# A change to a kernel

A Trainium2 kernel in Tile for eight cores. Each change is traced through the code before it is run; then its result is given, and at the end why.

## The inputs

From the reference program:

~~~python
kernel_name = 'mk_xattn_seq_d2_seqx_r2_433d2f'
~~~

The reference program's inputs, by name, type and shape, before any split over the cores:

~~~text
x: bfloat16 [4, 1024, 512]
ctx_1024: bfloat16 [4, 1024, 512]
L0_xattn_Wq1: bfloat16 [16, 512, 32]
L0_xattn_Wk1: bfloat16 [16, 512, 32]
L0_xattn_Wv1: bfloat16 [16, 512, 32]
L0_xattn_Wq2: bfloat16 [16, 512, 32]
L0_xattn_Wk2: bfloat16 [16, 512, 32]
L0_xattn_Wv2: bfloat16 [16, 512, 32]
L0_xattn_ln1_g: bfloat16 [512]
L0_xattn_ln1_b: bfloat16 [512]
L0_xattn_ln2_g: bfloat16 [512]
L0_xattn_ln2_b: bfloat16 [512]
L0_xattn_ln3_g: bfloat16 [512]
L0_xattn_ln3_b: bfloat16 [512]
L0_xattn_fc1_w: bfloat16 [512, 512]
L0_xattn_fc1_b: bfloat16 [512]
L0_xattn_fc2_w: bfloat16 [512, 512]
L0_xattn_fc2_b: bfloat16 [512]
~~~

## The kernel

This version passes the check below.

~~~python
import numpy as np
import ml_dtypes
import concourse.bass as bass
import concourse.tile as tile
from concourse import mybir
from concourse.masks import make_identity
from concourse.libnrt import PhysicalAddress, get_dma_mask_from_physical, logical_to_physical_core_id
from concourse.kernels.custom_comms.operand import DstId, remote_transfer
BF = mybir.dt.bfloat16
F32 = mybir.dt.float32
ALU = mybir.AluOpType
ACTF = mybir.ActivationFunctionType
AX = mybir.AxisListType
H, D, DK, S, B = 16, 512, 32, 1024, 4
EPS = 1e-5
NPT = 12
PVLAG = 7
GROUPS = [list(range(8))]
SCALE = 1.0 / np.sqrt(32.0)
SAFE_LO, SAFE_HI = 1e-25, 1e30
def input_shard_spec():
    four = (("core_a", "core_b"), None, None)
    return {"x": four, "ctx_1024": four}
def _consts():
    p = np.arange(128)
    a = p % 64
    i = np.arange(64)
    diag = np.zeros((2, 128, 2, 2, 64), np.float32)
    tidx = np.zeros((2, 128, 8), np.float32)
    tq = np.zeros((2, 128, 2, 4), np.float32)
    tkey = np.zeros((3, S), np.float32)
    for c in range(2):
        off = np.where(p < 64, c, 1 - c)
        tidx[c] = 128 * np.arange(8)[None, :] + 2 * a[:, None] + off[:, None]
        for qs in range(2):
            qoff = c if qs == 0 else 1 - c
            diag[c, :, qs] = ((2 * a + off)[:, None] <= (2 * i + qoff)[None, :])[:, None]
            tq[c, :, qs] = 256 * np.arange(4)[None, :] + 2 * p[:, None] + qoff
        tkey[c] = tidx[c].T.reshape(-1)
    tidx2 = np.zeros((128, 8), np.float32)
    for cp in range(2):
        for m in range(4):
            tidx2[:, cp * 4 + m] = 256 * m + 2 * p + cp
    tkey[2] = tidx2.T.reshape(-1)
    return diag.astype(ml_dtypes.bfloat16), tidx, tidx2, tkey, tq
def kernel(tc, ins, outs):
    nc = tc.nc
    x, ctx = ins["x"], ins["ctx_1024"]
    W = {k: ins["L0_xattn_" + k] for k in (
        "Wq1", "Wk1", "Wv1", "Wq2", "Wk2", "Wv2", "ln1_g", "ln1_b", "ln2_g", "ln2_b",
        "ln3_g", "ln3_b", "fc1_w", "fc1_b", "fc2_w", "fc2_b")}
    out = outs[0]
    pid = nc.partition_id()
    par = nc.snap(pid % 2)
    npar = nc.snap(1 - par)
    bat = nc.snap(pid // 2)
    diag_np, tidx_np, tidx2_np, tkey_np, tq_np = _consts()
    diag_d = nc.inline_tensor(diag_np, name="diagc")
    tidx_d = nc.inline_tensor(tidx_np, name="tidxc")
    tidx2_d = nc.inline_tensor(tidx2_np, name="tidx2c")
    tkey_d = nc.inline_tensor(tkey_np, name="tkeyc")
    tq_d = nc.inline_tensor(tq_np, name="tqc")
    from contextlib import ExitStack
    PE, ACT, DVE, POOL = (mybir.EngineType.PE, mybir.EngineType.Activation,
                          mybir.EngineType.DVE, mybir.EngineType.Pool)
    with ExitStack() as es:
        cp = es.enter_context(tc.tile_pool(name="const", bufs=1))
        big = es.enter_context(tc.tile_pool(name="big", bufs=1))
        stg = es.enter_context(tc.tile_pool(name="stg", bufs=3))
        ptp = es.enter_context(tc.tile_pool(name="pt", bufs=NPT))
        wk = es.enter_context(tc.tile_pool(name="wk", bufs=2))
        sm = es.enter_context(tc.tile_pool(name="sm", bufs=3))
        psp = es.enter_context(tc.tile_pool(name="ps", bufs=1, space=bass.MemoryType.PSUM))
        es.enter_context(tc.manual_schedule(engines={PE, ACT, DVE, POOL, mybir.EngineType.SP}))
        def bank(b, shape, dtype=F32):
            two = int(np.prod(shape[1:])) * (2 if dtype == BF else 4) > 2048
            return psp.tile(shape, dtype, name="bk%d%s" % (b, "w" if two else ""), offset=2048 * b)
        def pair_exchange(moves):
            dsts = [d for d, _ in moves]
            with tc.collective(replica_groups=GROUPS, shared_outs=dsts, sems=2) as cc:
                passed = cc.remote_sem_update_broadcast(cc.sems[1]).ins
                n = 0
                for arm in tc.SwitchCoreId([POOL], n=128):
                    to = logical_to_physical_core_id(arm.logical ^ 1, arm.node_id_4, trn_type="TRN2")
                    mask = get_dma_mask_from_physical(arm.pa.phys, to)
                    pa = PhysicalAddress.from_phys(to)
                    n = len(moves) * bin(mask).count("1")
                    for d, s in moves:
                        cc.remote_dma_fused([remote_transfer(
                            dst_ids=[DstId(rid=pa.rid, pnc=pa.pnc)], dma_engine_mask=mask,
                            remote_sem=cc.sems[0].sem, src=s, dst=d)])
                cc.wait_inc(cc.sems[0], n, acquire=dsts)
                cc.wait_inc(cc.sems[1], passed.remote_sem_inc(), acquire=dsts)
        x_sb = big.tile([128, 8, D], BF, name="x_sb", tag="A")
        xv = x[0].rearrange("(j p two) d -> two p j d", p=64, two=2)
        for j in range(0, 8, 4):
            nc.sync.dma_start(out=x_sb[0:64, j:j + 4, :], in_=xv[bass.ds(par, 1)].squeeze(0)[:, j:j + 4])
            nc.scalar.dma_start(out=x_sb[64:128, j:j + 4, :], in_=xv[bass.ds(npar, 1)].squeeze(0)[:, j:j + 4])
        def load_half(name, eng, pool, dst=None, which=None):
            t = pool.tile([128, 8, 4, DK], BF, name="wst" if pool is stg else "w_" + name) if dst is None else dst
            wv = W[name].rearrange("(c h) (p j) k -> c p h (j k)", c=2, p=128)
            eng.dma_start(out=t[:].rearrange("p h j k -> p h (j k)") if dst is None else t,
                          in_=wv[bass.ds(par if which is None else which, 1)].squeeze(0))
            return t
        def relayout(dst, src, eng=None):
            (eng or nc.vector).tensor_copy(dst.rearrange("p j (h k) -> p h j k", k=DK), src)
        wk1n = load_half("Wk1", nc.sync, stg)
        wq1n = load_half("Wq1", nc.scalar, stg)
        wv1 = load_half("Wv1", nc.sync, big)
        x0T = cp.tile([128, 4], BF, name="x0T")
        nc.scalar.dma_start(out=x0T[:], in_=x[0, 0].rearrange("(p j) -> p j", p=128))
        diag = cp.tile([128, 2, 128], BF, name="diag")
        nc.scalar.dma_start(out=diag[:], in_=diag_d[bass.ds(par, 1)].squeeze(0).rearrange("p q a i -> p q (a i)"))
        tidx = cp.tile([128, 8], F32, name="tidx")
        nc.scalar.dma_start(out=tidx[:], in_=tidx_d[bass.ds(par, 1)].squeeze(0))
        ctx_sb = big.tile([128, 2, 4, D], BF, name="ctx_sb")
        cv = ctx[0].rearrange("(m p two) d -> two p m d", p=128, two=2)
        for c in range(2):
            nc.sync.dma_start(out=ctx_sb[:, c], in_=cv[c])
        xo = big.tile([128, 4, D], BF, name="xo")
        xov = x[0].rearrange("(m p two) d -> two p m d", p=128, two=2)
        wk2n = load_half("Wk2", nc.sync, stg)
        wv2 = load_half("Wv2", nc.sync, big)
        nc.sync.dma_start(out=xo[:], in_=xov[bass.ds(par, 1)].squeeze(0))
        wq2n = stg.tile([128, 16, 4, DK], BF, name="wst")
        load_half("Wq2", nc.sync, None, wq2n[:, 0:8].rearrange("p h j k -> p h (j k)"), par)
        load_half("Wq2", nc.sync, None, wq2n[:, 8:16].rearrange("p h j k -> p h (j k)"), npar)
        fcn = []
        for nme in ("fc1_w", "fc2_w"):
            t = stg.tile([128, 4, D], BF, name="wst")
            nc.sync.dma_start(out=t[:], in_=W[nme].rearrange("(c p) i -> p c i", p=128))
            fcn.append(t)
        tidx2 = cp.tile([128, 8], F32, name="tidx2")
        nc.sync.dma_start(out=tidx2[:], in_=tidx2_d[:, :])
        cols = cp.tile([128, 5, 4], BF, name="cols")
        for i, (nme, pat) in enumerate((("fc1_b", "(c p) -> p c"), ("ln2_g", "(c p) -> p c"), ("ln2_b", "(c p) -> p c"),
                                        ("ln3_g", "(p c) -> p c"), ("ln3_b", "(p c) -> p c"))):
            nc.sync.dma_start(out=cols[:, i, :], in_=W[nme].rearrange(pat, p=128))
        bc = {}
        for nme in ("ln1_g", "ln1_b", "ln2_g", "ln2_b", "fc2_b", "ln3_g", "ln3_b"):
            t = cp.tile([128, D], BF, name="bc_" + nme)
            nc.sync.dma_start(out=t[:], in_=W[nme][:].partition_broadcast(128))
            bc[nme] = t
        ident = cp.tile([128, 128], BF, name="ident")
        make_identity(nc, ident[:])
        ones = cp.tile([128, 128], BF, name="ones")
        nc.vector.memset(ones[:], 1.0)
        mhalf = cp.tile([128, 1], F32, name="mhalf")
        nc.vector.memset(mhalf[:], -0.5)
        colf = cp.tile([128, 5, 4], F32, name="colf")
        def vcopy(o, i):
            nc.vector.tensor_copy(o, i)
        def acopy(o, i):
            nc.scalar.copy(o, i)
        K1T = big.tile([128, 2, S], BF, name="K1T")
        Q1T = big.tile([128, 2, 2, 512], BF, name="Q1T")
        V1 = big.tile([128, 8, 8, 33], BF, name="V1")
        xT = big.tile([128, 4, S], BF, name="xT", tag="E")
        wk1 = big.tile([128, 4, 256], BF, name="wk1")
        wq1 = big.tile([128, 4, 256], BF, name="wq1")
        wk2 = big.tile([128, 4, 256], BF, name="wk2")
        wq2 = big.tile([128, 4, 512], BF, name="wq2")
        ctxT = big.tile([128, 4, S], BF, name="ctxT")
        V2 = [big.tile([128, 8, 8, 33], BF, name="V2_%d" % i) for i in range(2)]
        lens = cp.tile([128, 2, H], F32, name="lens")
        dnx = [0]
        def dn(shape, dtype=F32):
            dnx[0] ^= 1
            return bank(6 + dnx[0], shape, dtype)
        def qcols(k, qs):
            return xT[:, k, :].rearrange("p (j two i) -> p j two i", two=2, i=64)[:, :, qs, :]
        def projT(dst, w, chunk, rhs_of_k, cpy, b=None):
            ps = dn([128, 512]) if b is None else bank(b, [128, 512])
            for k in range(4):
                nc.tensor.matmul(ps[:], w[:, k, 128 * chunk:128 * chunk + 128], rhs_of_k(k),
                                 start=(k == 0), stop=(k == 3))
            cpy(dst, ps[:])
        def k1_half(chunk, half, cpy=vcopy, b=None):
            projT(K1T[:, chunk, half * 512:(half + 1) * 512], wk1, chunk,
                  lambda k: xT[:, k, half * 512:(half + 1) * 512], cpy, b)
        def q1_part(chunk, qs, part, cpy=vcopy, b=None):
            ps = dn([128, 256]) if b is None else bank(b, [128, 256])
            for k in range(4):
                v = xT[:, k, :].rearrange("p (j two i) -> p j two i", two=2, i=64)
                nc.tensor.matmul(ps[:], wq1[:, k, 128 * chunk:128 * chunk + 128], v[:, 4 * part:4 * part + 4, qs, :],
                                 start=(k == 0), stop=(k == 3))
            cpy(Q1T[:, qs, chunk, 256 * part:256 * part + 256], ps[:])
        def q1_set(chunk, qs, cpy=vcopy, b=None):
            projT(Q1T[:, qs, chunk, :], wq1, chunk, lambda k: qcols(k, qs), cpy, b)
        def vproj2(dst, w, src, t, cpy=vcopy, b=None):
            ps = dn([128, 2, 256]) if b is None else bank(b, [128, 2, 256])
            for i in range(2):
                for k in range(4):
                    nc.tensor.matmul(ps[:, i, :], src[:, k, (t + i) * 128:(t + i + 1) * 128], w[:, :, k, :],
                                     start=(k == 0), stop=(k == 3))
            cpy(dst[:, t:t + 2, :, 0:32], ps[:].rearrange("p t (h k) -> p t h k", k=32))
        def block_q0(q0, name, n):
            bd = cp.tile([128, n, 4], BF, name="bd_" + name)
            nc.vector.memset(bd[:], 0.0)
            for j in range(4):
                vcopy(bd[32 * j:32 * j + 32, :, j], q0[32 * j:32 * j + 32, :])
            return bd
        def row0_energy(ps, kt, bd, n):
            for t in range(8):
                for ch in range(n):
                    nc.tensor.matmul(ps[:, t, 4 * ch:4 * ch + 4], kt(ch)[:, t * 128:(t + 1) * 128],
                                     bd[:, ch, :], start=True, stop=True)
        def row0_count(ps, n, m1):
            nz = sm.tile([128, 8, H], F32, name="nz")[:, :, 0:n]
            nc.vector.tensor_scalar(nz, ps[:], 0.0, None, op0=ALU.not_equal)
            if m1 is not None:
                nc.vector.tensor_tensor(nz, nz, m1.unsqueeze(2).broadcast_to([128, 8, n]), op=ALU.mult)
            cnt = sm.tile([128, H], F32, name="cnt")[:, 0:n]
            nc.vector.tensor_reduce(cnt, nz.rearrange("p t h -> p h t"), axis=AX.X, op=ALU.add)
            cntb = sm.tile([128, H], BF, name="cntb")[:, 0:n]
            vcopy(cntb, cnt)
            return cntb
        def allsum(cntb, n, b=None):
            pl = dn([128, n]) if b is None else bank(b, [128, n])
            nc.tensor.matmul(pl[:], ones[:], cntb, start=True, stop=True)
            return pl
        def len_mask(pl, n, tix, ln):
            vcopy(ln, pl[:])
            vm = sm.tile([128, 8, H], F32, name="vm")[:, :, 0:n]
            nc.vector.tensor_tensor(vm, tix[:].unsqueeze(2).broadcast_to([128, 8, n]),
                                    ln.unsqueeze(1).broadcast_to([128, 8, n]), op=ALU.is_lt)
            return vm
        def mask_v(V, vm, h0, n, eng):
            eng.tensor_tensor(V[:, :, h0:h0 + n, :], V[:, :, h0:h0 + n, :],
                              vm.unsqueeze(3).broadcast_to([128, 8, n, 33]), op=ALU.mult)
        nc.gpsimd.memset(V1[:, :, :, 32], 1.0)
        nc.gpsimd.memset(V2[0][:, :, :, 32], 1.0)
        def x_tile(j, cpy):
            ps = bank((6, 7, 4, 5)[j % 4], [128, 4, 128], BF)
            for k in range(4):
                nc.tensor.transpose(ps[:, k, :], x_sb[:, j, k::4], ident[:])
            cpy(xT[:, :, j * 128:(j + 1) * 128], ps[:])
        for j in range(4):
            x_tile(j, acopy if j % 2 else vcopy)
        relayout(wk1[:], wk1n)
        relayout(wq1[:], wq1n)
        for j in range(4, 6):
            x_tile(j, acopy)
        k1_half(0, 0, acopy, 6)
        q1_part(0, 1, 0, vcopy, 7)
        k1_half(1, 0, acopy, 0)
        q1_part(1, 1, 0, vcopy, 1)
        for j in range(6, 8):
            x_tile(j, acopy if j == 6 else vcopy)
        q0ps = bank(5, [128, 2])
        q0 = cp.tile([128, 2], BF, name="q0")
        m0 = cp.tile([128, 4], F32, name="m0")
        def phase1_gen():
            for t in range(0, 8, 2):
                vproj2(V1, wv1, xT, t, vcopy)
                yield
                if t == 2:
                    for ch in range(2):
                        for k in range(4):
                            nc.tensor.matmul(q0ps[:, ch:ch + 1], wq1[:, k, 128 * ch:128 * ch + 128], x0T[:, k:k + 1],
                                             start=(k == 0), stop=(k == 3))
                    vcopy(q0[:], q0ps[:])
                    bd1 = block_q0(q0, "q1", 2)
            k1_half(0, 1)
            yield
            k1_half(1, 1)
            yield
            q1_part(0, 0, 0)
            q1_part(1, 0, 0)
            yield
            ps = dn([128, 8, 8])
            row0_energy(ps, lambda ch: K1T[:, ch], bd1, 2)
            cb = row0_count(ps, 8, None)
            yield
            q1_part(0, 1, 1)
            q1_part(1, 1, 1)
            pl = allsum(cb, 8)
            vm = len_mask(pl, 8, tidx, lens[:, 0, 0:8])
            for h0 in (0, 4):
                mask_v(V1, vm[:, :, h0:h0 + 4], h0, 4, nc.vector)
            yield
            q1_part(0, 0, 1)
            q1_part(1, 0, 1)
            yield
            for k in range(4):
                ps = dn([128, S], BF)
                for j in range(8):
                    nc.tensor.transpose(ps[:, j * 128:(j + 1) * 128], ctx_sb[:, j // 4, j % 4, k::4], ident[:])
                (acopy if k % 2 else vcopy)(ctxT[:, k, :], ps[:])
                if k == 1:
                    relayout(wk2[:], wk2n)
                if k == 3:
                    relayout(wq2[:], wq2n[:])
                    vcopy(colf[:], cols[:])
                yield
            for ch in range(2):
                for half in range(2):
                    projT(K2T[0][:, ch, half * 512:(half + 1) * 512], wk2, ch,
                          lambda k: ctxT[:, k, half * 512:(half + 1) * 512], acopy if half else vcopy)
                    yield
            for t in range(0, 8, 2):
                vproj2(V2[0], wv2, ctxT, t, vcopy)
                yield
            yield
            pair_exchange([(K2T[1], K2T[0]), (V2[1][:], V2[0][:])])
            yield
        fT = [big.tile([128, 4, D], BF, name="fT%d" % n) for n in range(2)]
        def fc_gen():
            for n in range(2):
                for i in range(4):
                    ps = bank(7, [128, 512], BF)
                    for o in range(4):
                        nc.tensor.transpose(ps[:, o * 128:(o + 1) * 128], fcn[n][:, o, i * 128:(i + 1) * 128], ident[:])
                    vcopy(fT[n][:, i, :], ps[:])
                    yield
        def step(g, n=1):
            for _ in range(n):
                if next(g, "end") == "end":
                    return False
            return True
        K2all = big.tile([128, 2, 2, S], BF, name="K2all", tag="A")
        K2T = [K2all[:, i] for i in range(2)]
        z1 = big.tile([128, 4, D], F32, name="z1", tag="C")
        zo = big.tile([128, 4, 256], F32, name="zo")
        zx = big.tile([128, 4, 256], BF, name="zx")
        zr = [big.tile([128, 2, 256], BF, name="zr%d" % i) for i in range(2)]
        Dall = big.tile([128, 2, 4, H], F32, name="Dall")
        pend = []
        pvt = {}
        def burst1(qs, m, ch, js):
            d = 64 if js[0] == 2 * m + 1 else 0
            n = 128 * len(js)
            tiles = [bank(2 * p, [128, 2, 512]) for p in range(2)]
            for i, j in enumerate(js):
                o = d if i == 0 else 0
                for r in range(4):
                    nc.tensor.matmul(tiles[r // 2][:, r % 2, 128 * i + o:128 * i + 128],
                                     K1T[32 * r:32 * r + 32, ch, j * 128:(j + 1) * 128],
                                     Q1T[32 * r:32 * r + 32, qs, ch, m * 128 + o:m * 128 + 128], start=True, stop=True)
            pts = []
            for p in range(2):
                pt = ptp.tile([128, 2, 512], BF, name="pt")
                if d:
                    nc.gpsimd.memset(pt[:, :, 0:64], 0.0)
                nc.scalar.activation(pt[:, :, d:n], tiles[p][:, :, d:n], ACTF.Exp, scale=SCALE)
                if d:
                    nc.gpsimd.tensor_tensor(pt[:, :, 64:192], pt[:, :, 64:192],
                                            diag[:, qs].unsqueeze(1).broadcast_to([128, 2, 128]), op=ALU.mult)
                pts.append(pt)
            pend.append((qs, m, ch, js, pts))
        units = []
        for qs, m in ((1, 0), (1, 1), (0, 0), (0, 1), (1, 2), (1, 3), (0, 2), (0, 3)):
            for ch in range(2):
                if m < 2:
                    units.append((qs, m, ch, [1, 0] if m == 0 else [3, 2, 0, 1]))
                else:
                    units.append((qs, m, ch, [0, 1, 2, 3]))
                    units.append((qs, m, ch, [5, 4] if m == 2 else [7, 6, 4, 5]))
        def add_own(m, z1):
            cs = bass.ds(co, 256)
            nc.vector.scalar_tensor_tensor(z1[:, m, cs], zo[:, m, :], m0[:, m:m + 1], xo[:, m, cs],
                                           op0=ALU.mult, op1=ALU.add)
        def add_recv(m, z1):
            cs = bass.ds(cn, 256)
            nc.vector.scalar_tensor_tensor(z1[:, m, cs], zr[m // 2][:, m % 2, :], m0[:, m:m + 1], xo[:, m, cs],
                                           op0=ALU.mult, op1=ALU.add)
        co = nc.snap(par * 256)
        cn = nc.snap(npar * 256)
        def pv1(qs, m, ch, js, pts):
            first, last = js[0] in (0, 1, 3), js[0] == 2 * m + 1
            if ch == 0 and first:
                pvt[0] = bank(4 + m % 2, [128, 8, 33])
            pv = pvt[0]
            for r in range(4):
                for i, j in enumerate(js):
                    nc.tensor.matmul(pv[:, 4 * ch + r, :], pts[r // 2][:, r % 2, i * 128:(i + 1) * 128],
                                     V1[:, j, 4 * ch + r, :], start=(ch == 0 and r == 0 and first and i == 0),
                                     stop=(last and i == len(js) - 1), skip_group_check=True)
            if ch == 1 and last:
                dv = Dall[:, 0, m, 8 * qs:8 * qs + 8]
                vcopy(dv, pv[:, :, 32])
                ri = sm.tile([128, 8], F32, name="ri")
                nc.vector.reciprocal(ri[:], dv)
                nc.vector.tensor_tensor((zx if qs else zo)[:, m, :].rearrange("p (h k) -> p h k", k=32),
                                        pv[:, :, 0:32], ri[:].unsqueeze(2).broadcast_to([128, 8, 32]), op=ALU.mult)
                if qs == 0:
                    add_own(m, z1)
        def ln_stats(y):
            st = sm.tile([128, 6], F32, name="st")
            nc.vector.bn_stats(st[:], y)
            mv = sm.tile([128, 2], F32, name="mv")
            nc.vector.bn_aggr(mv[:], st[:])
            nc.vector.tensor_scalar(mv[:, 1:2], mv[:, 1:2], EPS, None, op0=ALU.add)
            rs = sm.tile([128, 1], F32, name="rs")
            nc.gpsimd.tensor_tensor(rs[:], mv[:, 1:2], mhalf[:], op=ALU.pow)
            return mv, rs
        def ln_apply(o, y, mv, rs, g, b):
            nc.vector.scalar_tensor_tensor(y, y, mv[:, 0:1], g, op0=ALU.subtract, op1=ALU.mult)
            nc.vector.scalar_tensor_tensor(o, y, rs[:], b, op0=ALU.mult, op1=ALU.add)
        def gain_bias(o, xh, g, b, eng):
            t = wk.tile([128, D], F32, name="gb")
            eng.tensor_tensor(t[:], xh[:], g, op=ALU.mult)
            eng.tensor_tensor(o[:], t[:], b, op=ALU.add)
        def transpose4(src_bf, strided, b):
            n = 4 // len(b)
            pss = [bank(x, [128, n, 128], BF) for x in b]
            for k in range(4):
                s = src_bf[:, k::4] if strided else src_bf[:, k * 128:(k + 1) * 128]
                nc.tensor.transpose(pss[k // n][:, k % n, :], s, ident[:])
            return [pss[k // n][:, k % n, :] for k in range(4)], pss
        def evac_gb(srcs, ig, name, engs):
            xt = wk.tile([128, 4, 128], BF, name=name)
            for k in range(4):
                if engs[k] == "A":
                    nc.scalar.activation(xt[:, k, :], srcs[k], ACTF.Identity, scale=colf[:, ig, k:k + 1],
                                         bias=colf[:, ig + 1, k:k + 1])
                else:
                    nc.vector.tensor_scalar(xt[:, k, :], srcs[k], colf[:, ig, k:k + 1], colf[:, ig + 1, k:k + 1],
                                            op0=ALU.mult, op1=ALU.add)
            return xt
        x1b = big.tile([128, 4, D], BF, name="x1b")
        mine = cp.tile([128, 8], BF, name="mine")
        m1o = cp.tile([128, 4], F32, name="m1o")
        Q2T = big.tile([128, 4, 512], BF, name="Q2T")
        def ln1(m, zt=None):
            zt = z1 if zt is None else zt
            mv, rs = ln_stats(zt[:, m, :])
            ln_apply(x1b[:, m, :], zt[:, m, :], mv, rs, bc["ln1_g"][:], bc["ln1_b"][:])
        def q2a(m):
            _, (ps,) = transpose4(x1b[:, m, :], True, [7])
            xt = wk.tile([128, 4, 128], BF, name="xt")
            vcopy(xt[:], ps[:])
            return xt
        def q2b(m, xt, cpy):
            ps = bank(6, [128, 512])
            for ch in range(4):
                for k in range(4):
                    nc.tensor.matmul(ps[:, ch * 128:(ch + 1) * 128], wq2[:, k, 128 * ch:128 * ch + 128], xt[:, k, :],
                                     start=(k == 0), stop=(k == 3))
            cpy(Q2T[:, :, m * 128:(m + 1) * 128], ps[:].rearrange("p (c t) -> p c t", c=4))
        def find_m1():
            nc.vector.tensor_reduce(m1o[:], x1b[:], axis=AX.X, op=ALU.max, apply_absolute_value=True)
            nc.vector.tensor_scalar(m1o[:], m1o[:], 0.0, None, op0=ALU.is_gt)
        def k2ch(ch):
            return K2T[ch // 2][:, ch % 2]
        bb = cp.tile([128, 4, D], BF, name="bb")
        every = cp.tile([128, 8, 8], BF, name="every")
        m1k = cp.tile([128, 8], F32, name="m1k")
        def share_row0(with_m1):
            if with_m1:
                vcopy(mine[:, 0:4], m1o[:])
            else:
                nc.vector.memset(mine[:, 0:4], 1.0)
            vcopy(mine[:, 4:8], Q2T[:, :, 0])
            with tc.collective(replica_groups=GROUPS, shared_outs=[every[:]], sems=1) as cc:
                (recv,) = cc.sems
                inc = cc.remote_dma_broadcast_einops(every[:], mine[:], remote_sem=recv, repeat="R p f -> S p R f")
                cc.wait_inc(recv, inc, acquire=[every[:]])
        def cross_lens_gen(with_m1):
            sel = cp.tile([128, 2, 8], BF, name="sel")
            vcopy(sel[:], every[:].rearrange("p (b c) f -> p b c f", c=2)[:, bass.ds(bat, 1)].squeeze(1))
            vcopy(m1k[:].rearrange("p (c m) -> p c m", c=2), sel[:, :, 0:4])
            q02 = cp.tile([128, 2, 2], BF, name="q02")
            q0v = sel[:, 0, 4:8].rearrange("p (a c) -> p a c", a=2)
            vcopy(q02[:, 0, :], q0v[:, bass.ds(par, 1)].squeeze(1))
            vcopy(q02[:, 1, :], q0v[:, bass.ds(npar, 1)].squeeze(1))
            bd2 = block_q0(q02[:].rearrange("p a c -> p (a c)"), "q2", 4)
            yield
            ps = bank(7, [128, 8, H])
            row0_energy(ps, k2ch, bd2, 4)
            cb = row0_count(ps, H, m1k[:] if with_m1 else None)
            yield
            pl = allsum(cb, H, 7)
            vm2 = len_mask(pl, H, tidx2, lens[:, 1, :])
            if not with_m1:
                for g, eng in ((0, nc.vector), (1, nc.gpsimd), (2, nc.vector), (3, nc.gpsimd)):
                    mask_v(V2[g // 2], vm2[:, :, 4 * g:4 * g + 4], 4 * (g % 2), 4, eng)
            yield
        scr = [0]
        def next_sc(shape):
            t = bank(2 * (scr[0] % 3), shape)
            scr[0] += 1
            return t
        z2s = {}
        pv2t = [None]
        def burst2(m, ch, half, mid):
            tiles = [next_sc([128, 2, 4, 128]) for _ in range(2)]
            kt = k2ch(ch)
            for tt in range(4):
                t = half * 4 + tt
                for r in range(4):
                    nc.tensor.matmul(tiles[r // 2][:, r % 2, tt, :], kt[32 * r:32 * r + 32, t * 128:(t + 1) * 128],
                                     Q2T[32 * r:32 * r + 32, ch, m * 128:(m + 1) * 128], start=True, stop=True)
            pts = []
            for p in range(2):
                pt = ptp.tile([128, 2, 4, 128], BF, name="pt")
                nc.scalar.activation(pt[:], tiles[p][:], ACTF.Exp, scale=SCALE)
                pts.append(pt)
                if p == 0:
                    for f in mid:
                        f()
            pend.append((m, ch, half, pts))
        def pv2(m, ch, half, pts):
            if ch % 2 == 0 and half == 0:
                pv2t[0] = bank(6, [128, 8, 33])
            pv = pv2t[0]
            for r in range(4):
                for tt in range(4):
                    t = half * 4 + tt
                    hh = 4 * (ch % 2) + r
                    nc.tensor.matmul(pv[:, hh, :], pts[r // 2][:, r % 2, tt, :], V2[ch // 2][:, t, hh, :],
                                     start=(hh == 0 and t == 0), stop=(t == 7), skip_group_check=True)
            if ch % 2 == 1 and half == 1:
                oc = ch // 2
                if oc == 0:
                    z2s[m] = wk.tile([128, D], F32, name="z2")
                po = wk.tile([128, 8, 33], F32, name="po")
                vcopy(po[:], pv[:])
                dsl = Dall[:, 1, m, 8 * oc:8 * oc + 8]
                vcopy(dsl, po[:, :, 32])
                ri = sm.tile([128, 8], F32, name="ri2")
                nc.vector.reciprocal(ri[:], dsl)
                zz = wk.tile([128, 8, 32], F32, name="zz")
                nc.vector.tensor_tensor(zz[:], po[:, :, 0:32], ri[:].unsqueeze(2).broadcast_to([128, 8, 32]), op=ALU.mult)
                add2(m, oc, zz[:].rearrange("p h k -> p (h k)"))
        def add2(m, oc, zz):
            cs = bass.ds(cn if oc else co, 256)
            nc.vector.tensor_tensor(z2s[m][:, cs], zz, x1b[:, m, cs], op=ALU.add)
        mids = []
        ga_tags = ["E", "C", "E", "C"]
        def norm(y, name):
            mv, rs = ln_stats(y)
            xh = wk.tile([128, D], BF, name=name)
            nc.vector.tensor_scalar(xh[:], y, mv[:, 0:1], rs[:], op0=ALU.subtract, op1=ALU.mult)
            return xh
        def gather(ob, m):
            ga = big.tile([128, 8, D], BF, name="ga", tag=ga_tags[m])
            with tc.collective(replica_groups=GROUPS, shared_outs=[ga[:]], sems=1) as cc:
                (recv,) = cc.sems
                inc = cc.remote_dma_broadcast_einops(ga[:], ob, remote_sem=recv, repeat="R p f -> S p R f")
                cc.wait_inc(recv, inc, acquire=[ga[:]])
            nc.sync.dma_start(out=out.rearrange("b (m p c) d -> m p b c d", p=128, c=2)[m],
                              in_=ga[:].rearrange("p (b c) d -> p b c d", c=2))
        def post(m, tail):
            xh = norm(z2s[m][:], "xh")
            yield "N2"
            srcs, _ = transpose4(xh, False, [0, 1] if tail == 2 else [7])
            xt = evac_gb(srcs, 1, "xt", "AAVV" if tail == 2 else "VVVV")
            x2b = wk.tile([128, D], BF, name="x2b")
            gain_bias(x2b, xh, bc["ln2_g"][:], bb[:, m, :], nc.gpsimd)
            yield "T1"
            nb = 2 if tail == 2 else 1
            hT = wk.tile([128, 4, 128], BF, name="hT")
            pss = [bank((2 + i) if tail == 2 else 7, [128, 4 // nb, 128]) for i in range(nb)]
            src = [pss[o * nb // 4][:, o % (4 // nb), :] for o in range(4)]
            for o in range(4):
                for i in range(4):
                    nc.tensor.matmul(src[o], fT[0][:, i, o * 128:(o + 1) * 128], xt[:, i, :],
                                     start=(i == 0), stop=(i == 3))
                if o == 1 and tail == 2:
                    for q in range(2):
                        nc.scalar.activation(hT[:, q, :], src[q], ACTF.Relu, bias=colf[:, 0, q:q + 1])
            for o in range(2 if tail == 2 else 0, 4):
                nc.vector.tensor_scalar(hT[:, o, :], src[o], colf[:, 0, o:o + 1], 0.0, op0=ALU.add, op1=ALU.max)
            yield "F1"
            ps2 = bank(7, [128, 512])
            for o in range(4):
                nc.tensor.matmul(ps2[:], hT[:, o, :], fT[1][:, o, :], start=(o == 0), stop=(o == 3))
            y3 = wk.tile([128, D], F32, name="y3")
            nc.vector.scalar_tensor_tensor(y3[:], ps2[:], m0[:, m:m + 1], x2b[:], op0=ALU.mult, op1=ALU.add)
            xh = norm(y3[:], "xh")
            yield "F2"
            srcs, _ = transpose4(xh, True, [0, 1] if tail == 2 else [7])
            xt3 = evac_gb(srcs, 3, "xt3", ("VVVV", "AAAA", "AAVV")[tail])
            x3 = wk.tile([128, D], BF, name="x3")
            gain_bias(x3, xh, bc["ln3_g"][:], bc["ln3_b"][:], nc.gpsimd)
            yield "T3"
            nm = sm.tile([128, 2], F32, name="nm")
            pr = wk.tile([128, S], BF, name="pr")
            rsum = sm.tile([128, 2], F32, name="rsum")
            if tail:
                s1s = [bank((4 if tail == 1 else 2) + i, [128, 512]) for i in range(2)]
            else:
                s1 = next_sc([128, S])
                s1s = [s1[:, 0:512], s1[:, 512:1024]]
            for half in range(2):
                for k in range(4):
                    nc.tensor.matmul(s1s[half][:], xt3[:, k, :], ctxT[:, k, half * 512:half * 512 + 512],
                                     start=(k == 0), stop=(k == 3))
                if tail == 2:
                    nc.vector.tensor_reduce(nm[:, half:half + 1], s1s[half][:], axis=AX.X, op=ALU.max, negate=True)
            if tail == 1:
                yield "S1"
                for half in range(2):
                    nc.vector.tensor_reduce(nm[:, half:half + 1], s1s[half][:], axis=AX.X, op=ALU.max, negate=True)
            if tail:
                nc.vector.tensor_tensor(nm[:, 0:1], nm[:, 0:1], nm[:, 1:2], op=ALU.min)
                for half in range(2):
                    nc.scalar.activation(pr[:, half * 512:half * 512 + 512], s1s[half][:], ACTF.Exp, bias=nm[:, 0:1],
                                         accum_out=rsum[:, half:half + 1])
            else:
                nc.vector.tensor_reduce(nm[:, 0:1], s1[:], axis=AX.X, op=ALU.max, negate=True)
                mids.append(lambda: nc.scalar.activation(pr[:], s1[:], ACTF.Exp, bias=nm[:, 0:1],
                                                         accum_out=rsum[:, 0:1]))
            yield "S"
            pT = wk.tile([128, S], BF, name="pT")
            rr = sm.tile([128, 1], F32, name="rr")
            if tail:
                for half in range(2):
                    pst = bank((6, 0)[tail - 1] + half, [128, 512], BF)
                    for t in range(4):
                        c = half * 512 + t * 128
                        nc.tensor.transpose(pst[:, t * 128:(t + 1) * 128], pr[:, c:c + 128], ident[:])
                    (acopy if half or tail == 1 else vcopy)(pT[:, half * 512:half * 512 + 512], pst[:])
                nc.vector.tensor_tensor(rsum[:, 0:1], rsum[:, 0:1], rsum[:, 1:2], op=ALU.add)
            else:
                pst = bank(7, [128, S], BF)
                for t in range(8):
                    nc.tensor.transpose(pst[:, t * 128:(t + 1) * 128], pr[:, t * 128:(t + 1) * 128], ident[:])
                vcopy(pT[:], pst[:])
            nc.vector.reciprocal(rr[:], rsum[:, 0:1])
            yield "PT"
            if tail == 2:
                gas = [big.tile([128, 8, 256], BF, name="ga256_%d" % c, tag="G%d" % c) for c in range(2)]
                ohs = [wk.tile([128, 256], BF, name="oh") for c in range(2)]
                with tc.collective(replica_groups=GROUPS, shared_outs=[g[:] for g in gas], sems=2) as cc:
                    incs = []
                    for c in range(2):
                        cs = slice(c * 256, c * 256 + 256)
                        ps3 = bank(4 + c, [128, 256])
                        for t in range(8):
                            nc.tensor.matmul(ps3[:], pT[:, t * 128:(t + 1) * 128], ctx_sb[:, t // 4, t % 4, cs],
                                             start=(t == 0), stop=(t == 7))
                        nc.vector.scalar_tensor_tensor(ohs[c][:], ps3[:], rr[:], x3[:, cs], op0=ALU.mult, op1=ALU.add)
                        incs.append(cc.remote_dma_broadcast_einops(gas[c][:], ohs[c][:], remote_sem=cc.sems[c],
                                                                   repeat="R p f -> S p R f"))
                    for c in range(2):
                        cc.wait_inc(cc.sems[c], incs[c], acquire=[gas[c][:]])
                for c in range(2):
                    ov = out.rearrange("b (m p c) d -> m p b c d", p=128, c=2)[m][:, :, :, c * 256:c * 256 + 256]
                    gv = gas[c][:].rearrange("p (b c) d -> p b c d", c=2)
                    nc.sync.dma_start(out=ov[:, :, 0], in_=gv[:, :, 0])
                    nc.scalar.dma_start(out=ov[:, :, 1], in_=gv[:, :, 1])
                yield "V"
                return
            ob = wk.tile([128, D], BF, name="ob")
            ps3 = bank(6 if tail else 7, [128, 512])
            for t in range(8):
                if t == 4:
                    yield "Va"
                nc.tensor.matmul(ps3[:], pT[:, t * 128:(t + 1) * 128], ctx_sb[:, t // 4, t % 4, :],
                                 start=(t == 0), stop=(t == 7))
            yield "Vb"
            nc.vector.scalar_tensor_tensor(ob[:], ps3[:], rr[:], x3[:], op0=ALU.mult, op1=ALU.add)
            yield "O"
            gather(ob[:], m)
            yield "G"
        flagi = cp.tile([128, 1], mybir.dt.int32, name="flagi")
        def flag_gen():
            lo = sm.tile([128, 128], F32, name="lo")
            dfl = Dall[:].rearrange("p a m h -> p (a m h)")
            nc.vector.tensor_scalar(lo[:], dfl, SAFE_LO, None, op0=ALU.is_ge)
            nc.vector.scalar_tensor_tensor(lo[:], dfl, SAFE_HI, lo[:], op0=ALU.is_le, op1=ALU.mult)
            okm = sm.tile([128, 1], F32, name="okm")
            nc.vector.tensor_reduce(okm[:], lo[:], axis=AX.X, op=ALU.min)
            okm1 = sm.tile([128, 1], F32, name="okm1")
            nc.vector.tensor_reduce(okm1[:], m1o[:], axis=AX.X, op=ALU.min)
            nc.vector.tensor_tensor(okm[:], okm[:], okm1[:], op=ALU.mult)
            bad = cp.tile([128, 2], BF, name="bad")
            nc.vector.tensor_scalar(bad[:], okm[:].broadcast_to([128, 2]), 0.5, None, op0=ALU.is_lt)
            yield
            bads = cp.tile([128, 8, 2], BF, name="bads")
            with tc.collective(replica_groups=GROUPS, shared_outs=[bads[:]], sems=1) as cc:
                (recv,) = cc.sems
                inc = cc.remote_dma_broadcast_einops(bads[:], bad[:], remote_sem=recv, repeat="R p f -> S p R f")
                cc.wait_inc(recv, inc, acquire=[bads[:]])
            yield
            fps = bank(6, [128, 16])
            nc.tensor.matmul(fps[:], ones[:], bads[:].rearrange("p r f -> p (r f)"), start=True, stop=True)
            fm = sm.tile([128, 1], F32, name="fm")
            nc.vector.tensor_reduce(fm[:], fps[:], axis=AX.X, op=ALU.max)
            vcopy(flagi[:], fm[:])
            yield
        bg = phase1_gen()
        lensg = cross_lens_gen(False)
        LAG1 = 5
        for sl, u in enumerate(units):
            burst1(*u)
            step(bg, 2 if sl < 6 else 1)
            while len(pend) > (LAG1 if sl < 10 else max(2, 16 - sl)):
                pv1(*pend.pop(0))
            if sl == 8:
                nc.vector.tensor_reduce(m0[:], xo[:], axis=AX.X, op=ALU.max, apply_absolute_value=True)
                nc.vector.tensor_scalar(m0[:], m0[:], 0.0, None, op0=ALU.is_gt)
            if sl == 9:
                pair_exchange([(zr[0][:], zx[:, 0:2])])
            if sl == 18:
                pair_exchange([(zr[1][:], zx[:, 2:4])])
            if 12 <= sl < 16:
                nc.gpsimd.tensor_scalar(bb[:, sl - 12, :], bc["fc2_b"][:], m0[:, sl - 12:sl - 11], None, op0=ALU.mult)
            if sl in (13, 15, 22):
                m = {13: 0, 15: 1, 22: 2}[sl]
                add_recv(m, z1)
                ln1(m)
            if sl in (15, 17):
                xt_ = q2a((sl - 15) // 2)
            if sl in (16, 18):
                q2b((sl - 16) // 2, xt_, acopy)
            if sl == 19:
                share_row0(False)
            if sl > 20:
                step(lensg)
        while step(bg):
            pass
        while pend:
            pv1(*pend.pop(0))
        add_recv(3, z1)
        ln1(3)
        def early_gen():
            yield from lensg
            xt = q2a(2)
            yield
            q2b(2, xt, vcopy)
            yield
            xt = q2a(3)
            yield
            q2b(3, xt, vcopy)
            yield
            for m in range(4):
                nc.gpsimd.tensor_tensor(bb[:, m, :], bb[:, m, :], bc["ln2_b"][:], op=ALU.add)
            yield from fc_gen()
            find_m1()
        bg = early_gen()
        plan = {}
        for m, slots in enumerate(((9, 11, 12, 13, 15, 16, 18, 19, 20, 20, 21),
                                   (17, 19, 21, 22, 24, 25, 27, 30, 31, 31),
                                   (25, 27, 28, 29))):
            for st in slots:
                plan.setdefault(st, []).insert(0, m)
        chain = [post(m, t) for m, t in enumerate((0, 0, 1, 2))]
        for sl in range(32):
            mid, mids = mids, []
            burst2(sl // 8, (sl % 8) // 2, sl % 2, mid)
            step(bg)
            lag = 2 if sl >= 4 else 4
            while len(pend) > (lag if sl < 30 else 1):
                pv2(*pend.pop(0))
            for m in plan.get(sl, ()):
                step(chain[m])
        step(bg)
        while pend:
            pv2(*pend.pop(0))
        fl = flag_gen()
        for who in (3,
                    1,
                    2,
                    2,
                    3,
                    2,
                    3,
                    fl,
                    3,
                    2,
                    fl,
                    2, 2,
                    3,
                    3,
                    2, 2,
                    3,
                    3,
                    fl):
            step(who if who is fl else chain[who])
        def attn_max(e, pen, qt, kt, vt, tkey, lim, mrow, z, mk):
            ps = bank(0, [128, S])
            for half in range(2):
                nc.tensor.matmul(ps[:, half * 512:(half + 1) * 512], qt, kt[:, half * 512:(half + 1) * 512],
                                 start=True, stop=True)
            nc.vector.tensor_scalar(pen[:], tkey[:], lim, -3e38, op0=ALU.is_gt, op1=ALU.mult)
            if mrow is None:
                nc.vector.tensor_tensor(e[:], ps[:], pen[:], op=ALU.add)
            else:
                nc.vector.tensor_tensor(e[:], ps[:], mrow[:], op=ALU.mult)
                nc.vector.tensor_tensor(e[:], e[:], pen[:], op=ALU.add)
            nm = sm.tile([128, 1], F32, name="nm")
            nc.vector.tensor_reduce(nm[:], e[:], axis=AX.X, op=ALU.max, negate=True)
            nc.vector.tensor_scalar(nm[:], nm[:], float(SCALE), None, op0=ALU.mult)
            P = ptp.tile([128, S], BF, name="pt")
            den = sm.tile([128, 1], F32, name="rsum")
            nc.scalar.activation(P[:], e[:], ACTF.Exp, bias=nm[:], scale=SCALE, accum_out=den[:])
            pst = bank(7, [128, S], BF)
            for t in range(8):
                nc.tensor.transpose(pst[:, t * 128:(t + 1) * 128], P[:, t * 128:(t + 1) * 128], ident[:])
            PT = ptp.tile([128, S], BF, name="pt")
            vcopy(PT[:], pst[:])
            po = bank(6, [128, 33])
            for t in range(8):
                nc.tensor.matmul(po[:], PT[:, t * 128:(t + 1) * 128], vt(t), start=(t == 0), stop=(t == 7))
            nc.vector.reciprocal(den[:], den[:])
            nc.vector.tensor_scalar(z, po[:, 0:32], den[:], mk, op0=ALU.mult, op1=ALU.mult)
        flag = nc.values_load(flagi[0:1, 0:1], min_val=0, max_val=128)
        with tc.If(flag > 0):
            lenm = sm.tile([128, 2, H], F32, name="lenm")
            tq = sm.tile([128, 2, 4], F32, name="tq")
            nc.sync.dma_start(out=tq[:], in_=tq_d[bass.ds(par, 1)].squeeze(0))
            tkey = stg.tile([128, S], F32, name="wst")
            pen = stg.tile([128, S], F32, name="wst")
            mrow = stg.tile([128, S], F32, name="wst")
            e = big.tile([128, S], F32, name="e_max", tag="E")
            nc.sync.dma_start(out=tkey[:], in_=tkey_d[bass.ds(par, 1), :].squeeze(0).partition_broadcast(128))
            nc.vector.tensor_scalar(lenm[:, 0, 0:8], lens[:, 0, 0:8], -1.0, None, op0=ALU.add)
            z1s = big.tile([128, 4, D], F32, name="z1", tag="C")
            ga_tags[:] = "CCCC"
            for qs in (1, 0):
                for m in range(4):
                    for h in range(8):
                        ch, r = h // 4, h % 4
                        lim = sm.tile([128, 1], F32, name="nm1")
                        nc.vector.tensor_tensor(lim[:], tq[:, qs, m:m + 1], lenm[:, 0, h:h + 1], op=ALU.min)
                        attn_max(e, pen, Q1T[32 * r:32 * r + 32, qs, ch, m * 128:(m + 1) * 128],
                                 K1T[32 * r:32 * r + 32, ch], lambda t: V1[:, t, h, :], tkey, lim[:], None,
                                 (zx if qs else zo)[:, m, 32 * h:32 * h + 32], 1.0)
                if qs:
                    pair_exchange([(zr[0][:], zx[:, 0:2])])
                    pair_exchange([(zr[1][:], zx[:, 2:4])])
            for m in range(4):
                add_own(m, z1s)
                add_recv(m, z1s)
                ln1(m, z1s)
                q2b(m, q2a(m), vcopy)
            find_m1()
            share_row0(True)
            for _ in cross_lens_gen(True):
                pass
            ps = bank(0, [128, S])
            for t in range(8):
                dg = wk.tile([128, 128], BF, name="xh")
                nc.vector.tensor_scalar(dg[:], ident[:], m1k[:, t:t + 1], None, op0=ALU.mult)
                nc.tensor.matmul(ps[:, t * 128:(t + 1) * 128], ones[:], dg[:], start=True, stop=True)
            vcopy(mrow[:], ps[:])
            for t in range(0, 8, 2):
                vproj2(V2[0], wv2, ctxT, t, vcopy, 4)
            pair_exchange([(V2[1][:], V2[0][:])])
            for v in V2:
                nc.vector.tensor_tensor(v[:, :, :, 0:32], v[:, :, :, 0:32],
                                        m1k[:].unsqueeze(2).unsqueeze(3).broadcast_to([128, 8, 8, 32]), op=ALU.mult)
            nc.sync.dma_start(out=tkey[:], in_=tkey_d[2, :].partition_broadcast(128))
            nc.vector.tensor_scalar(lenm[:, 1, :], lens[:, 1, :], -1.0, None, op0=ALU.add)
            for m in range(4):
                z2s[m] = wk.tile([128, D], F32, name="z2")
                for oc in range(2):
                    zz = wk.tile([128, 8, 32], F32, name="zz")
                    for h in range(8):
                        ch, r = 2 * oc + h // 4, h % 4
                        attn_max(e, pen, Q2T[32 * r:32 * r + 32, ch, m * 128:(m + 1) * 128],
                                 k2ch(ch)[32 * r:32 * r + 32], lambda t: V2[oc][:, t, h, :], tkey,
                                 lenm[:, 1, 8 * oc + h:8 * oc + h + 1], mrow, zz[:, h, :], m1o[:, m:m + 1])
                    add2(m, oc, zz[:].rearrange("p h k -> p (h k)"))
                g = post(m, 0)
                while step(g):
                    while mids:
                        mids.pop(0)()
~~~

## The check

Each version is built for the chip and then run in the instruction-level simulator with its race detector on. The run must end, and the outputs must be finite and agree with the reference within bounds. A version can fail by a data race, a semaphore race, a deadlock, NaN or inf, wrong values, a read of memory that it has not written, or a refusal by the build. The simulator fills memory that was never written with NaN and refuses most reads of bytes that still belong to an earlier tile. Tile gives a tile its slot at its first write; tiles of one tag take their slots in the order in which the code first writes them, while other ready work may be reordered; a deadlock over slots is found when the kernel is built.

## Change 1, to the kernel above

~~~diff
--- before.py
+++ after.py
@@ -277,7 +277,7 @@
             pl = allsum(cb, 8)
             vm = len_mask(pl, 8, tidx, lens[:, 0, 0:8])
             for h0 in (0, 4):
-                mask_v(V1, vm[:, :, h0:h0 + 4], h0, 4, nc.vector)
+                mask_v(V1, vm[:, :, h0:h0 + 4], h0, 4, nc.gpsimd if h0 else nc.vector)
             yield
             q1_part(0, 0, 1)
             q1_part(1, 0, 1)
@@ -421,7 +421,7 @@
         x1b = big.tile([128, 4, D], BF, name="x1b")
         mine = cp.tile([128, 8], BF, name="mine")
         m1o = cp.tile([128, 4], F32, name="m1o")
-        Q2T = big.tile([128, 4, 512], BF, name="Q2T")
+        Q2T = [big.tile([128, 4, 128], BF, name="Q2T%d" % i) for i in range(4)]
         def ln1(m, zt=None):
             zt = z1 if zt is None else zt
             mv, rs = ln_stats(zt[:, m, :])
@@ -431,13 +431,13 @@
             xt = wk.tile([128, 4, 128], BF, name="xt")
             vcopy(xt[:], ps[:])
             return xt
-        def q2b(m, xt, cpy):
-            ps = bank(6, [128, 512])
+        def q2b(m, xt, cpy, b=6):
+            ps = bank(b, [128, 512])
             for ch in range(4):
                 for k in range(4):
                     nc.tensor.matmul(ps[:, ch * 128:(ch + 1) * 128], wq2[:, k, 128 * ch:128 * ch + 128], xt[:, k, :],
                                      start=(k == 0), stop=(k == 3))
-            cpy(Q2T[:, :, m * 128:(m + 1) * 128], ps[:].rearrange("p (c t) -> p c t", c=4))
+            cpy(Q2T[m][:], ps[:].rearrange("p (c t) -> p c t", c=4))
         def find_m1():
             nc.vector.tensor_reduce(m1o[:], x1b[:], axis=AX.X, op=ALU.max, apply_absolute_value=True)
             nc.vector.tensor_scalar(m1o[:], m1o[:], 0.0, None, op0=ALU.is_gt)
@@ -451,7 +451,7 @@
                 vcopy(mine[:, 0:4], m1o[:])
             else:
                 nc.vector.memset(mine[:, 0:4], 1.0)
-            vcopy(mine[:, 4:8], Q2T[:, :, 0])
+            vcopy(mine[:, 4:8], Q2T[0][:, :, 0])
             with tc.collective(replica_groups=GROUPS, shared_outs=[every[:]], sems=1) as cc:
                 (recv,) = cc.sems
                 inc = cc.remote_dma_broadcast_einops(every[:], mine[:], remote_sem=recv, repeat="R p f -> S p R f")
@@ -490,7 +490,7 @@
                 t = half * 4 + tt
                 for r in range(4):
                     nc.tensor.matmul(tiles[r // 2][:, r % 2, tt, :], kt[32 * r:32 * r + 32, t * 128:(t + 1) * 128],
-                                     Q2T[32 * r:32 * r + 32, ch, m * 128:(m + 1) * 128], start=True, stop=True)
+                                     Q2T[m][32 * r:32 * r + 32, ch, :], start=True, stop=True)
             pts = []
             for p in range(2):
                 pt = ptp.tile([128, 2, 4, 128], BF, name="pt")
@@ -686,7 +686,7 @@
         LAG1 = 5
         for sl, u in enumerate(units):
             burst1(*u)
-            step(bg, 2 if sl < 6 else 1)
+            step(bg, 2 if sl < 8 else 1)
             while len(pend) > (LAG1 if sl < 10 else max(2, 16 - sl)):
                 pv1(*pend.pop(0))
             if sl == 8:
@@ -698,15 +698,15 @@
                 pair_exchange([(zr[1][:], zx[:, 2:4])])
             if 12 <= sl < 16:
                 nc.gpsimd.tensor_scalar(bb[:, sl - 12, :], bc["fc2_b"][:], m0[:, sl - 12:sl - 11], None, op0=ALU.mult)
-            if sl in (13, 15, 22):
-                m = {13: 0, 15: 1, 22: 2}[sl]
+            if sl in (13, 16):
+                m = (sl - 13) // 3
                 add_recv(m, z1)
                 ln1(m)
-            if sl in (15, 17):
-                xt_ = q2a((sl - 15) // 2)
-            if sl in (16, 18):
-                q2b((sl - 16) // 2, xt_, acopy)
-            if sl == 19:
+            if sl in (15, 18):
+                xt_ = q2a((sl - 15) // 3)
+            if sl in (17, 20):
+                q2b((sl - 17) // 3, xt_, acopy)
+            if sl == 18:
                 share_row0(False)
             if sl > 20:
                 step(lensg)
@@ -714,22 +714,24 @@
             pass
         while pend:
             pv1(*pend.pop(0))
-        add_recv(3, z1)
-        ln1(3)
         def early_gen():
-            yield from lensg
-            xt = q2a(2)
-            yield
-            q2b(2, xt, vcopy)
-            yield
-            xt = q2a(3)
-            yield
-            q2b(3, xt, vcopy)
-            yield
-            for m in range(4):
-                nc.gpsimd.tensor_tensor(bb[:, m, :], bb[:, m, :], bc["ln2_b"][:], op=ALU.add)
-            yield from fc_gen()
-            find_m1()
+            fcg = fc_gen()
+            for sl in range(14):
+                if sl in (1, 4):
+                    m = 2 + sl // 4
+                    add_recv(m, z1)
+                    ln1(m)
+                if sl in (4, 7):
+                    xt = q2a(2 + (sl - 4) // 3)
+                if sl in (6, 9):
+                    q2b(2 + (sl - 6) // 3, xt, vcopy, 7)
+                if sl in (0, 2, 3, 5, 8, 10):
+                    step(fcg, 2 if sl in (0, 8) else 1)
+                if 2 <= sl < 6:
+                    nc.gpsimd.tensor_tensor(bb[:, sl - 2, :], bb[:, sl - 2, :], bc["ln2_b"][:], op=ALU.add)
+                if sl == 13:
+                    find_m1()
+                yield
         bg = early_gen()
         plan = {}
         for m, slots in enumerate(((9, 11, 12, 13, 15, 16, 18, 19, 20, 20, 21),
@@ -851,7 +853,7 @@
                     zz = wk.tile([128, 8, 32], F32, name="zz")
                     for h in range(8):
                         ch, r = 2 * oc + h // 4, h % 4
-                        attn_max(e, pen, Q2T[32 * r:32 * r + 32, ch, m * 128:(m + 1) * 128],
+                        attn_max(e, pen, Q2T[m][32 * r:32 * r + 32, ch, :],
                                  k2ch(ch)[32 * r:32 * r + 32], lambda t: V2[oc][:, t, h, :], tkey,
                                  lenm[:, 1, 8 * oc + h:8 * oc + h + 1], mrow, zz[:, h, :], m1o[:, m:m + 1])
                     add2(m, oc, zz[:].rearrange("p h k -> p (h k)"))
~~~

### Trace

1. Hunks in order.
 - (a) `mask_v(V1, ...)` for `h0=4` moves to GpSimd.
 - (b) `Q2T` becomes four tiles `[128,4,128]`. `q2b` takes a bank `b` and writes `Q2T[m]`. `share_row0`, `burst2` and the fallback's `attn_max` read `Q2T[...]`.
 - (c) The phase-1 generator takes two steps per slot up to sl 7 instead of sl 5.
 - (d) `add_recv`/`ln1` run at sl 13 and 16, `q2a` at 15 and 18, `q2b` at 17 and 20, `share_row0` at 18.
 - (e) The row-block 2 and 3 work moves into `early_gen`, which is indexed 0..13, no longer drains `lensg`, steps `fc_gen` explicitly, and runs `q2b` on bank 7.

2. Hunk (a): is the operand legal on GpSimd, and are the two writes disjoint? V1 and `vm` come from `big` and `sm`, both SBUF, so the ban on GpSimd in PSUM that the Trainium skill states under "PSUM — Partial Sum Buffer" is not touched. Per t, V1 holds 8·33 = 264 elements: heads 0–3 take 0..131, heads 4–7 take 132..263. The ranges do not meet. `vm` is written by the vector `is_lt` and read on the other engine, a dependence Tile tracks. On Pool the step falls at sl 4, before the first exchange at sl 9, so it sits behind no remote wait. The first reader of V1 in `pv1` comes at sl 5 (six pending against five), after step 9 at sl 4.

3. Hunk (b): does any reader still use the old indexing? The printed uses are `q2b` (`Q2T[m][:]`, `[128,4,128]` against `"p (c t) -> p c t"`), `share_row0` (`Q2T[0][:, :, 0]`, `[128,4]` into `mine[:, 4:8]`), `burst2` (`Q2T[m][32*r:32*r+32, ch, :]`, `[32,128]`) and `attn_max` with the same slice. All four are converted. Space is 4·1024 bytes against 4096 before. The names `Q2T0..3` give four separate slots.

4. Hunk (c): number the yields of `phase1_gen`. V1 takes 1–4, K1 5–6, Q1 7, energy 8, mask 9, Q1 part 10, ctxT 11–14, K2 15–18, V2 19–22, an empty step 23, the exchange 24. After the change sl 7 ends with step 16, sl 11 runs 20, sl 13 runs 22, sl 15 runs 24. Formerly step 24 came at sl 17. Step 14 relayouts `wq2` at sl 6, well before `q2b` at 17.

5. Can the faster generator close a cycle over `pt` slots? NPT is 12 and each unit takes two. After sl 9 five units are pending. At sl 10 the limit is 6, so nothing is popped and six units fill all 12 slots. At sl 11 `burst1` asks for a 13th tile before `pv1(*pend.pop(0))` frees unit 5. The exp (and the Pool memset, as unit 11 has js `[5, 4]`) must therefore wait for matmuls that come later on PE. Does PE meet anything behind that exp first?
 - The burst's matmuls need banks 0–3, freed by the exps of sl 10.
 - Step 20 is then `vproj2(V2[0], ..., 2, vcopy)`. It reads ctxT, complete at step 14, and writes the `dn` bank last used two calls ago, by step 18, whose `acopy` was queued at sl 9, ahead of the stalled exp.
 - `pv1` of unit 5 follows and reads pts already made.

 PE reaches the release, so no cycle forms. At sl 6 and 7 the count is five pending plus one, 12 tiles, without a stall.

6. Two generator steps in sl 6 (13, 14) and sl 7 (15, 16): do `dn` banks get reused early? They alternate 6 and 7. Step 14 waits for step 12's `acopy`, step 16 for step 14's, both earlier in ACT order. `fc2_w` takes `wk2n`'s slot after the step 12 relayout, and `cols` loads behind it on SP. `vcopy(colf[:], cols[:])` is in step 14, after step 12 on DVE, so it waits for nothing behind itself.

7. The exchange of K2T and V2 at sl 15: is its source complete? K2T[0] ends at step 18 (sl 9), V2[0] at step 22 (sl 13), and its ones column comes from an early memset. K2all's tag A was held by `x_sb`, last read by `x_tile(7)`. Order of collectives: sl 9 zr[0], sl 15 K2/V2, sl 18 zr[1], sl 18 `every`; each core runs the same order, so Pool waits pair up.

8. Hunk (d), by number. `(sl-13)//3` gives 0 at 13 and 1 at 16. `q2a` gives 0 at 15 and 1 at 18; `q2b` gives 0 at 17 and 1 at 20, so `xt_` is never overwritten unread. At sl 13, 14 units have been appended and 3 remain, so units 0..10 are done; units 4–7 held qs 0, m 0 and 1, so `add_own` for both has run. `m0` is written at sl 8, and unit 5, the first with `add_own`, pops at sl 11. `share_row0` at 18 reads `Q2T[0]`, written at 17.

9. With `yield from lensg` gone, is the mask of V2 ever skipped? `units` has 8 + 16 = 24 entries, so `sl > 20` steps it at 21, 22, 23. `cross_lens_gen` has three yields and its `mask_v` loop lies before the third. It is finished in code order. Its inputs are `every` (sl 18) and K2T (sl 15). Its bank 7 tiles at 22 and 23 follow `q2a(1)` at 18.

10. Hunk (e), run by hand.
 - sl 0: two fc blocks. sl 1: `m = 2 + 0`, `add_recv(2)`, `ln1(2)`. sl 4: `m = 3`, then `q2a(2)`. sl 6: `q2b(2)`. sl 7: `q2a(3)`. sl 9: `q2b(3)`. sl 13: `find_m1`.
 - fc steps are 2+1+1+1+2+1 = 8, matching the eight yields, ending at sl 10; F1 of chain 0 is at slot 12.
 - zr[1] arrived at sl 18 of phase 1, and `while pend` drained the qs 0 units, so z1 rows 2 and 3 are written.
 - `Q2T[2]` is first read at sl 16, `Q2T[3]` at 24, later than 6 and 9.
 - `bb[:, 0..3]` is updated at sl 2–5, before T1 at slot 11.

11. Does bank 7 clash? Each `q2a`, `q2b` and fc block writes and evacuates its tile in one step; chain 0 first uses bank 7 at slot 11. `[128,512]` F32 is 2048 bytes, one bank. `pv2` holds bank 6 from sl 4 over several slots, and no early work now enters it. The `xt` pool has two slots, and each tile is read before the second next one.

12. Late consumers: z1's last access is at sl 4, before `ga` of tag C. `x1b` row 2 is read by `add2` after sl 16. `m1o` is written at sl 13, ahead of `flag_gen`. `early_gen` gets 33 steps for 14 yields, so nothing is left over.

13. Weighing: no fault was found. The riskiest new access is the `pt` slot wait at sl 11 beside the shifted generator step, closed by `vproj2(V2[0], wv2, ctxT, t, vcopy)` needing only a bank freed at sl 9. The forecast is that the version should pass.

Verdict before the run: it passes the check (chance of passing: 88 in 100).

### Result

The version passed the check.

## Why change 1 passed

A near version deadlocked:

~~~text
concourse.bass_interp.DeadlockException: Deadlock detected!
Tile bk6_2636 (needed by I-2637, InstMatmult from kernel.py::438) is waiting for a slot of tag 'offset=12288 bytes=2048 bufs=1 align_bytes=32' of pool 'ps' (bufs=1); all of that tag's slots are held by bk6_2502.
If the tiles on a line above must be live at the same time, raise bufs= for their tag or give some of them another tag.
If tiles on the same bytes must be live at the same time, give one of them other bytes, for example with offset= or a larger ring window.
Core 0, ins I-2638, InstMatmult from kernel.py::438 deadlocked waiting for instruction I-2637, InstMatmult from kernel.py::438 to start in instruction I-2638
[cut]
~~~

From that version to this one:

~~~diff
--- before.py
+++ after.py
@@ -432,6 +432,6 @@
             vcopy(xt[:], ps[:])
             return xt
-        def q2b(m, xt, cpy):
-            ps = bank(6, [128, 512])
+        def q2b(m, xt, cpy, b=6):
+            ps = bank(b, [128, 512])
             for ch in range(4):
                 for k in range(4):
@@ -725,5 +725,5 @@
                     xt = q2a(2 + (sl - 4) // 3)
                 if sl in (6, 9):
-                    q2b(2 + (sl - 6) // 3, xt, vcopy)
+                    q2b(2 + (sl - 6) // 3, xt, vcopy, 7)
                 if sl in (0, 2, 3, 5, 8, 10):
                     step(fcg, 2 if sl in (0, 8) else 1)
~~~

In `early_gen` the second late `q2b` runs at index 9, in the slot where `burst2` has reached unit 9. That is inside an accumulation `pv2` still holds. Pops begin at slot 4 (units 0 to 2). Unit 3 closes the first bank 6 tile at slot 5, and unit 4 opens the next with `pv2t[0] = bank(6, [128, 8, 33])` at slot 6, after `step(bg)`. Unit 7, whose `vcopy(po[:], pv[:])` frees it, pops at slot 9, again after `step(bg)`.

So on bank 6 the `q2b` of row 3 asks for the slot before unit 7's matmuls, on the same in-order PE queue. The call at index 6 falls in the gap between tiles and would not. The near run fits: `bk6_2636`, needed by matmul I-2637, waits for the one slot held by `bk6_2502`, and I-2638 waits for I-2637. Line 438 is the matmul in `q2b`. The repair gives another bank only to the two calls in `early_gen`, and of these only row 3's meets an open tile, so the holder `bk6_2502` is unit 4's tile.

`q2b(2 + (sl - 6) // 3, xt, vcopy, 7)` prevents it. Bank 7 is taken and evacuated within each step, and chain 0 first uses it at slot 11. In the earlier kernel `q2b` on bank 6 ran at slots 1 and 3, before slot 4. The rule (one slot per bank, freed after its last reader) comes from the code and the message.

On a chip. No chip run of this version is shown, and a pass in the simulator leaves that open.

The trace in hindsight. The forecast was right. Step 11 decided it: "`pv2` holds bank 6 from sl 4 over several slots, and no early work now enters it", which is the exact hazard the near version met. Step 13 named the `pt` wait at sl 11 as the riskiest place instead; the recount there (12 tiles, unit 5 freed after step 20) holds, and the run shows no deadlock from it. Step 7 says "so Pool waits pair up"; `cc.wait_inc` by default executes nothing and holds no engine, so it is not itself such a wait, and accesses to the acquired buffers wait for its counts. Step 10's "zr[1] arrived at sl 18 of phase 1" overstates: the exchange is only issued there, and the read of `zr[1]` in `add_recv` waits for its counts. The result also settles the doubts over the faster generator.

To carry over. When work moves later beside an accumulation kept open over several slots, list at which slot each bank's tile is opened and freed, and check that no moved matmul asks for that bank in between on the same queue.
